# A change to a kernel

A Trainium2 kernel in raw Bass. Each change is traced through the code before it is run; then its result is given, and at the end why.

## The inputs

The reference program's inputs, by name, type and shape:

~~~text
x: float32 [4, 256, 256]
ctx_1024: float32 [4, 256, 128]
L0_attn_wq: float32 [512, 256]
L0_attn_wk: float32 [128, 256]
L0_attn_wv: float32 [64, 256]
L0_attn_wo: float32 [256, 256]
L0_attn_lambda_q1: float32 [8]
L0_attn_lambda_k1: float32 [8]
L0_attn_lambda_q2: float32 [8]
L0_attn_lambda_k2: float32 [8]
L0_xattn_Wq: float32 [128, 128]
L0_xattn_bq: float32 [128]
L0_xattn_Wk: float32 [128, 128]
L0_xattn_bk: float32 [128]
L0_ffn_norm1_w: float32 [256]
L0_ffn_norm2_w: float32 [256]
L0_ffn_wq: float32 [256, 2048]
L0_ffn_wk: float32 [256, 512]
L0_ffn_wv: float32 [256, 512]
L0_ffn_wo: float32 [2048, 256]
L0_ffn_gate_w: float32 [256, 8]
L0_ffn_w1: float32 [8, 256, 512]
L0_ffn_w3: float32 [8, 256, 512]
L0_ffn_w2: float32 [8, 512, 256]
~~~

## The kernel

This version passes the check below. Parts that the changes do not touch are left out, as marked.

~~~python
from contextlib import ExitStack
import math
import numpy as np
import concourse.bass as bass
from concourse import mybir
P = 128
B, T, D = 4, 256, 256
TT, DT = T // P, D // P
H1, G1, HD1 = 32, 8, 8
REP1 = H1 // G1
PTN = 5
SLOT = 64
# ... lines 13 to 17 left out
NTOK = B * T
NT = NTOK // P
LAMBDA_INIT = 0.8 - 0.6 * math.exp(-0.3 * 12)
# ... lines 21 to 24 left out
AX = mybir.AxisListType
# ... lines 26 to 29 left out
class Ring:
    def __init__(self, filled, emptied, uses):
        self.filled, self.emptied, self.half = filled, emptied, uses // 2
    def wait_empty(self, eng, b, u):
        eng.wait_ge(self.emptied[u % 2], b * self.half + u // 2 + 1)
    def wait_filled(self, eng, b, u):
        eng.wait_ge(self.filled[u % 2], b * self.half + u // 2 + 1)
    def wait_emptied(self, eng, b, u):
        eng.wait_ge(self.emptied[u % 2], b * self.half + u // 2 + 2)
S_PROJ, S_KT, S_QT, S_MAX, S_QT2, S_EXP, S_USES = 0, 2, 4, 8, 32, 36, 60
A_NAMES = ["q2", "k2", "energy"]
for _g in range(G1):
    A_NAMES += [("pv", _g)] + ([("turn_o", _g - 1)] if _g else [])
A_NAMES += [("turn_o", G1 - 1), "turn_att1", "wo1", "turn_att2", "turn_x1", "x_m"]
A_USE = {name: n for n, name in enumerate(A_NAMES)}
K_NAMES = ["turn_n1", ("v3", 0), ("v3", 1)] + [("p3", c) for c in range((G3 + H3) // 2)]
for _c in range(H3 // 2 + 2):
    K_NAMES += [("pv3", _c - 2)] if _c > 1 else []
    K_NAMES += [("s3", 2 * _c), ("s3", 2 * _c + 1)] if _c < H3 // 2 else []
# ... lines 49 to 54 stand in the diff
    order = [(FRONT, "ctx", 0), (BACK, "n1", 0), (FRONT, "max", 0), (BACK, "n1 scale", 0), (FRONT, "max", 1), (FRONT, "max", 2),
             (FRONT, "energy", 0), (FRONT, "exp2", 0)]
    projections = [("t1", 0), ("v3", 0), ("v3", 1)] + [("p3", c) for c in range((G3 + H3) // 2)]
    maxima = list(range(3, 24))
    while projections:
        order += [(BACK, *projections.pop(0))]
        order += [(FRONT, "max", maxima.pop(0)) for _ in range(min(2, len(maxima)))]
        if not maxima and (FRONT, "packmax", 0) not in order:
            order += [(FRONT, "packmax", 0)]
    order += [(FRONT, "qt2", 0), (FRONT, "qt2", 1)]
    for g in range(G1 + 1):
        order += [(FRONT, "sTa", g)] if g < G1 else []
        order += [(BACK, "pv3", g - 2)] if g > 1 else []
        order += [(BACK, "s3", g), (BACK, "e3", g), (FRONT, "sTb", g)] if g < G1 else []
        order += [(FRONT, "pv", g - 1)] if g else []
# ... lines 70 to 72 left out
    order += [(HEAD, "proj", 0), (BACK, "pv3", G1 - 1), (FRONT, "ot", G1 - 1), (BACK, "wo3", 0), (FRONT, "at", 0), (HEAD, "pack", 0), (BACK, "wo3", 1),
              (FRONT, "wo", 0), (HEAD, "kt", 0), (FRONT, "a2t", 0), (BACK, "wo3", 2), (HEAD, "pack", 1), (FRONT, "x1t", 0),
              (BACK, "wo3", 3), (FRONT, "xm", 0), (HEAD, "kt", 1), (BACK, "n2", 0), (HEAD, "qt", 0), (BACK, "t2", 0),
# ... lines 76 to 79 left out
def decoder_kernel(nc, x, xT, ctxT, w1qkv, w1o, lam, w2q, w2k, b2, nw, w3q, w3k, w3v, w3o, gate,
                   e1, e3, e2, rope1, rope3, out, dbg=None):
    ctx = ExitStack()
    with ctx:
        def sb(name, shape, dt=F32):
            return ctx.enter_context(nc.sbuf_tensor(name, shape, dt))
# ... lines 86 to 91 left out
        def sem(name):
            return ctx.enter_context(nc.semaphore(name))
        psS = ctx.enter_context(nc.psum_tensor("psS", [P, 2, 1024], F32))
        psA = ctx.enter_context(nc.psum_tensor("psA", [P, 2, 512], F32))
        psK = ctx.enter_context(nc.psum_tensor("psK", [P, 2, 512], F32))
        ident = sb("ident", [P, P])
        identb = sb("identb", [P, P], BF16)
        maskb = sb("maskb", [P, P], BF16)
# ... lines 100 to 116 left out
        ew, el, eh, w3, wo3, QK3 = room(
            [("ew", [P, 2, 3072])],
            [("el", [P, 2, 3072], F32R), ("eh", [P, 2, 3072], F32R)],
            [("w3", [P, DT, (H3 + 2 * G3) * HD3]), ("wo3", [P, H3, D]), ("QK3", [P, G3 + H3, T])])
# ... lines 121 to 144 left out
        x2 = sb("x2", [P, TT, D])
# ... lines 146 to 154 left out
        x2b = sb("x2b", [P, TT, D])
        xnb = sb("xnb", [P, TT, D])
# ... lines 157 to 164 left out
        mx3 = sb("mx3", [P, 2, 4])
        sm3 = sb("sm3", [P, 2, 4])
        rc3 = sb("rc3", [P, 2, 4])
        P3 = sb("P3", [P, 2, 2, 384])
        PT3 = sb("PT3", [P, 2, 384])
        O3 = QK3[:, G3:G3 + H3, :]
        n2T_dram = nc.dram_tensor("n2T_dram", (B, P, DT, T), F32, kind="Internal").ap()
        acc_dram = nc.dram_tensor("acc_dram", (B, P, TT, D), F32, kind="Internal").ap()
# ... lines 173 to 204 left out
        S = Ring([sem(f"S_filled{i}") for i in range(2)], [sem(f"S_emptied{i}") for i in range(2)], S_USES)
        A = Ring([sem(f"A_filled{i}") for i in range(2)], [sem(f"A_emptied{i}") for i in range(2)], len(A_NAMES))
        K = Ring([sem(f"K_filled{i}") for i in range(2)], [sem(f"K_emptied{i}") for i in range(2)], len(K_NAMES))
# ... lines 208 to 235 left out
        max3 = sem("max3")
# ... lines 237 to 259 left out
        psT = psS[:, :, :].bitcast(BF16)
        block = ctx.enter_context(nc.Block())
        @block.sync
        def _(sp):
            sp.dma_start(wqkv1[:], w1qkv.rearrange("(k p) n -> p k n", p=P)).then_inc(ld_w1, 16)
            sp.dma_start(rope1s[:], rope1.rearrange("(t p) c d -> p t c d", p=P)).then_inc(ld_w1, 16)
            def load_xT(b):
                sp.dma_start(xTs[:], xT[bass.ds(b, 1), :, :].rearrange("o (k p) t -> p (o k) t", p=P)).then_inc(ld_xT, 16)
            def load_ctx(b):
                sp.dma_start(cTs[:], ctxT[bass.ds(b, 1), :, :].rearrange("o p t -> p (o t)")).then_inc(ld_c, 16)
            def load_x(b):
                sp.dma_start(xs[:], x[bass.ds(b, 1), :, :].rearrange("o (k p) d -> p (o k) d", p=P)).then_inc(ld_x, 16)
            def load_next(b):
                for t in range(TT):
                    S.wait_emptied(sp, b - 1, S_PROJ + t)
                load_xT(b)
                A.wait_emptied(sp, b - 1, A_USE["k2"])
                load_ctx(b)
                A.wait_emptied(sp, b - 1, A_USE["wo1"])
                load_x(b)
# ... lines 280 to 286 stand in the diff
            sp.dma_start(wq2[:], w2q).then_inc(ld_w2, 16)
            sp.dma_start(wk2[:], w2k).then_inc(ld_w2, 16)
            sp.dma_start(b2s[:], b2).then_inc(ld_w2, 16)
            sp.dma_start(nws[:], nw).then_inc(ld_small, 16)
            sp.dma_start(lams[:], lam.partition_broadcast(P)).then_inc(ld_small, 16)
            load_x(0)
            sp.dma_start(wo1[:], w1o.rearrange("(k p) n -> p k n", p=P)).then_inc(ld_w1o, 16)
            sp.dma_start(rope3s[:], rope3).then_inc(ld_w3v, 16)
            sp.dma_start(wv3, w3v.rearrange("(k p) n -> p k n", p=P)).then_inc(ld_w3v, 16)
            sp.dma_start(wk3, w3k.rearrange("(k p) n -> p k n", p=P)).then_inc(ld_w3k, 16)
            sp.dma_start(wq3, w3q.rearrange("(k p) n -> p k n", p=P)).then_inc(ld_w3q, 16)
            sp.dma_start(wo3[:], w3o.rearrange("(k p) n -> p k n", p=P)).then_inc(ld_w3o, 16)
            sp.dma_start(gates[:], gate.rearrange("(k p) n -> p k n", p=P)).then_inc(ld_gate, 16)
            load_next(1)
            with sp.Fori(0, B - 2) as b:
                load_next(b + 2)
                spill(b)
            spill(B - 2)
            def load_expert(e, i):
                for w, lo, k in ((e1, 0, DT), (e3, 1024, DT), (e2, 2048, FT)):
                    sp.dma_start(ew[:, i, lo:lo + 1024].rearrange("p (k f) -> p k f", k=k),
                                 w[bass.ds(e, 1), :, :].rearrange("o (k p) f -> p (o k) f", p=P)).then_inc(ld_e[i], 16)
            A.wait_emptied(sp, B - 1, A_USE["x_m"])
            sp.wait_ge(spilled, 1 + 32 * (B - 1))
            for b in range(B - 1):
# ... lines 312 to 318 stand in the diff
                for i in range(2):
                    sp.wait_ge(Y_filled[1], ep * NT + (i - 1) * NT // 2)
                    load_expert(ep * 2 + i, i)
            for t in range(NT):
                sp.wait_ge(fin_ready, t + 1)
                sp.dma_start(out.rearrange("b (t p) d -> p (b t) d", p=P)[:, t, :], acc[:, t, :]).then_inc(stored, 16)
            sp.wait_ge(stored, 16 * NT)
        @block.tensor
        def _(pe):
            mm = pe.matmul
            def project1(b):
                pe.wait_ge(ld_xT, b * 16 + 16)
                for t in range(TT):
                    S.wait_empty(pe, b, S_PROJ + t)
                    for lo, n in ((0, 512), (512, 192)):
                        for k in range(DT):
                            last = mm(psS[:, t, lo:lo + n], xTs[:, k, t * P:(t + 1) * P], wqkv1[:, k, lo:lo + n],
                                      start=(k == 0), stop=(k == DT - 1))
                    last.then_inc(S.filled[t], 1)
            def queries2(b):
                pe.wait_ge(ld_c, b * 16 + 16)
                for name, w in (("q2", wq2), ("k2", wk2)):
                    u = A_USE[name]
                    A.wait_empty(pe, b, u)
                    mm(psA[:, u % 2, 0:T], w[:], cTs[:], start=True, stop=True).then_inc(A.filled[u % 2], 1)
            def energy2(b):
# ... lines 345 to 347 left out
                for n in range(TT):
                    last = mm(psA[:, u % 2, n * T:(n + 1) * T], q2T[:, 0, n * P:(n + 1) * P], q2T[:, 1, :], start=True, stop=True)
                last.then_inc(A.filled[u % 2], 1)
            def turn(b, u, src):
                S.wait_empty(pe, b, u)
                for j in range(16):
                    last = pe.transpose(psT[:, u % 2, j * P:(j + 1) * P], src(j), identb[:])
                last.then_inc(S.filled[u % 2], 1)
# ... lines 356 to 361 left out
            def max_scores(b, n):
                if n == 0:
                    for u in (S_MAX - 2, S_MAX - 1):
                        S.wait_emptied(pe, b, u)
# ... lines 366 to 368 left out
                S.wait_empty(pe, b, u)
                for j in range(j0, j0 + pairs):
                    w = 2 * keys
                    o = psS[:, u % 2, (j - j0) * w:(j - j0 + 1) * w].rearrange("p (a k) -> p a k", a=2)
                    g = (j * 2) // REP1
                    mm(o, QT[:, s * 16 + j, t * P:(t + 1) * P], KT[:, s * G1 + g, :, 0:keys],
                       start=(j - j0) * w % 512 == 0, stop=True, skip_group_check=True)
                    last = mm(o[:, :, keys - P:keys], identb[:], maskb[:].unsqueeze(1).broadcast_to([P, 2, P]),
                              start=False, stop=True, skip_group_check=True)
                last.then_inc(S.filled[u % 2], 1)
            mask2 = maskTb[:].unsqueeze(1).broadcast_to([P, 2, P])
            def scoresT(b, g):
                if g == 0:
                    for u in (S_QT2 + 2, S_QT2 + 3):
                        S.wait_emptied(pe, b, u)
                u = S_EXP + 3 * g
                for s in range(2):
                    S.wait_empty(pe, b, u + s)
                    for a in range(2):
                        o = psS[:, (u + s) % 2, a * 512:(a + 1) * 512].rearrange("p (j q) -> p j q", q=T)
                        mm(o, KT[:, s * G1 + g, a, 0:P], QT[:, s * 16 + 2 * g:s * 16 + 2 * g + 2, :], start=True, stop=True)
                        last = mm(o[:, :, 0:P], identb[:], mask2, start=False, stop=True, skip_group_check=True)
                    last.then_inc(S.filled[(u + s) % 2], 1)
            def scoresT_second(b, g):
                u = S_EXP + 3 * g + 2
                S.wait_empty(pe, b, u)
                for s in range(2):
                    for a in range(2):
                        o = psS[:, u % 2, s * 512 + a * T:s * 512 + (a + 1) * T]
                        mm(o, KT[:, s * G1 + g, a, P:T], QT[:, s * 16 + 2 * g:s * 16 + 2 * g + 2, P:T], start=True, stop=False)
                        last = mm(o, identb[:], mask2, start=False, stop=True)
                last.then_inc(S.filled[u % 2], 1)
            def values1(b, g):
# ... lines 402 to 404 left out
                for c in (1, 2):
                    S.wait_emptied(pe, b, S_EXP + 3 * g + c)
                for j in range(4):
                    s, a = j // 2, j % 2
                    mm(o[32 * j:32 * j + 32, :], Vx[:, 0, g, :], PT[:, (3 * g + s) % PTN, a * 512:(a + 1) * 512], start=True, stop=True)
                for j in range(4):
                    s, a = j // 2, j % 2
                    last = mm(o[32 * j:32 * j + 32, :].rearrange("p (j q) -> p j q", j=2)[:, :, P:T], Vx[:, 1, g, :],
                              PT[:, (3 * g + 2) % PTN, s * 512 + a * T:s * 512 + (a + 1) * T].rearrange("p (j q) -> p j q", j=2),
                              start=False, stop=True, skip_group_check=True)
                last.then_inc(A.filled[u % 2], 1)
            def turn_o(b, g):
# ... lines 417 to 421 left out
                last.then_inc(A.filled[u % 2], 1)
            def turn4(ring, ps, b, u, src):
                ring.wait_empty(pe, b, u)
                for k in range(DT):
                    for t in range(TT):
                        last = pe.transpose(ps[:, u % 2, k * T + t * P:k * T + (t + 1) * P], src[:, t, k * P:(k + 1) * P], ident[:])
                last.then_inc(ring.filled[u % 2], 1)
            def rows(b, u, rhs):
                A.wait_empty(pe, b, u)
                for t in range(TT):
                    for k in range(DT):
                        last = mm(psA[:, u % 2, t * D:(t + 1) * D], tT[:, k, t * P:(t + 1) * P], rhs[:, k, :],
                                  start=(k == 0), stop=(k == DT - 1))
                last.then_inc(A.filled[u % 2], 1)
            def front(b, step, n):
# ... lines 437 to 459 left out
                elif step == "at":
                    pe.wait_ge(attn1, b + 1)
                    turn4(A, psA, b, A_USE["turn_att1"], att1)
                elif step == "wo":
                    A.wait_emptied(pe, b, A_USE["turn_att1"])
                    rows(b, A_USE["wo1"], wo1)
                elif step == "a2t":
                    pe.wait_ge(att2_ready, b + 1)
                    turn4(A, psA, b, A_USE["turn_att2"], att2)
                elif step == "x1t":
                    pe.wait_ge(x1_ready, b + 1)
                    turn4(A, psA, b, A_USE["turn_x1"], x1)
                elif step == "xm":
                    A.wait_emptied(pe, b, A_USE["turn_att2"])
# ... lines 474 to 487 stand in the diff
                    w, n = (wk3, h) if h < G3 else (wq3, h - G3)
                    for k in range(DT):
                        last = mm(psK[:, u % 2, a * T:(a + 1) * T], w[:, k, n * P:(n + 1) * P], nT[:, k, :],
                                  start=(k == 0), stop=(k == DT - 1))
# ... lines 492 to 520 stand in the diff
                    o = psK[:, u % 2, a * T:(a + 1) * T]
                    mm(o, V3[:, 0, g * P:(g + 1) * P], PT3[:, a, 0:T], start=True, stop=True)
                    last = mm(o[:, P:T], V3[:, 1, g * P:(g + 1) * P], PT3[:, a, T:384], start=False, stop=True,
                              skip_group_check=True)
                last.then_inc(K.filled[u % 2], 1)
            def out3(b, n):
# ... lines 527 to 534 stand in the diff
                    last = mm(psK[:, u % 2, 0:D], O3[:, h, t * P:(t + 1) * P], wo3[:, h, :],
                              start=(h == 0), stop=(h == H3 - 1))
                if half:
                    last.then_inc(K.filled[u % 2], 1)
# ... lines 539 to 545 stand in the diff
                    heads3_project(b, n)
                elif step == "s3":
                    scores3(b, n)
                elif step == "pt3":
                    turn_p(b, n)
                elif step == "pv3":
                    values3(b, n)
                elif step == "wo3":
# ... lines 554 to 560 stand in the diff
                        back(b, step, n)
                    else:
                        front(b + 1 + which, step, n)
            pe.wait_ge(consts_made, 1)
            pe.wait_ge(ld_w1, 32)
            pe.wait_ge(ld_w2, 48)
            for which, step, n in [(0, *x[1:]) for x in ORDER if x[0] == HEAD] + [x for x in ORDER if x[0] != BACK]:
                if step == "wo":
                    pe.wait_ge(ld_w1o, 16)
                front(which, step, n)
            for weights, count in ((ld_w3v, 32), (ld_w3k, 16), (ld_w3q, 16), (ld_w3o, 16)):
                pe.wait_ge(weights, count)
            with pe.Fori(0, B - 2) as b:
                one_pass(b, ORDER)
            one_pass(B - 2, [x for x in ORDER if x[0] != HEAD])
# ... lines 576 to 583 stand in the diff
                              start=(k == 0), stop=(k == DT - 1))
            last.then_inc(lg_filled, 1)
            def product3(o, pairs):
                for n, (lh, ll, rh, rl) in enumerate(pairs):
                    mm(o, lh, rl, start=(n == 0), stop=False)
                    mm(o, ll, rh, start=False, stop=False)
                    last = mm(o, lh, rh, start=False, stop=(n == len(pairs) - 1))
                return last
            pe.wait_ge(n2_split, 2)
            with pe.Fori(0, E // 2) as ep:
                for i in range(2):
                    pe.wait_ge(w_split, ep * 2 + i + 1)
                    for f in range(FT):
                        for c in range(2):
                            pe.wait_ge(U_read[c], ep * 8 + 4 * i + f + 1)
                            pe.wait_ge(hid_ready[c], ep * 8 + 4 * i + f + 1)
                            for w, half, filled in ((0, slice(0, 512), U_filled), (1, slice(512, 1024), W_filled)):
                                product3(psS[:, c, half],
                                         [(ehs[i][w][:, k, f * P:(f + 1) * P], els[i][w][:, k, f * P:(f + 1) * P],
                                           n2h[:, k, c * 512:(c + 1) * 512], n2l[:, k, c * 512:(c + 1) * 512]) for k in range(DT)])\
                                    .then_inc(filled[c], 1)
# ... lines 605 to 612 left out
        def _(dve):
# ... lines 614 to 616 left out
            def link(ins):
                ins.then_inc(vec_step, 1)
                n_[0] += 1
                dve.wait_ge(vec_step, base[0] + n_[0])
            def rope1_products(b, t):
                if t:
                    dve.wait_ge(low1, b * TT + t)
                S.wait_filled(dve, b, S_PROJ + t)
                qk = psS[:, t, 0:640].rearrange("p (h d) -> p h d", d=HD1)
# ... lines 626 to 631 left out
                v.tensor_copy(Vx[:, t, :, 0:HD1], psS[:, t, 640:704].rearrange("p (g d) -> p g d", d=HD1)).then_inc(S.emptied[t], 1)
            def pack(b, t):
                v.memset(qpack[:, t, :, 48:51], 0.0)
                if t:
                    S.wait_filled(dve, b, S_KT)
                for parts, src, done in (((0, 3), hib, high1), ((3, 2), midb, mid1), ((5, 1), lob, low1)):
                    dve.wait_ge(done, b * TT + t + 1)
                    lo, k = parts
                    v.tensor_copy(qpack[:, t, :, lo * 8:(lo + k) * 8].rearrange("p h (c d) -> p h c d", c=k),
# ... lines 641 to 647 left out
            def evac_k(b, t):
                u = S_KT + t
                S.wait_filled(dve, b, u)
                src = psT[:, u % 2, :].rearrange("p (j q) -> p j q", q=P)
                v.tensor_copy(KT[0:64, :, 0, t * P:(t + 1) * P], src[0:64])
                v.tensor_copy(KT[64:128, :, 1, t * P:(t + 1) * P], src[64:128]).then_inc(S.emptied[u % 2], 1)
            def evac_q(b, u0, t):
                u = u0 + 2 * t
                S.wait_filled(dve, b, u)
                v.tensor_copy(QT[:, 0:16, t * P:(t + 1) * P],
                              psT[:, u % 2, :].rearrange("p (j q) -> p j q", q=P)).then_inc(S.emptied[u % 2], 1)
            def maxima1(b, n):
                u = S_MAX + n
                s, t, j0, pairs = MAX_STEPS[n]
                S.wait_filled(dve, b, u)
                v.tensor_reduce(negm[:, t, s * H1 + 2 * j0:s * H1 + 2 * (j0 + pairs)],
                                psS[:, u % 2, :].rearrange("p (h k) -> p h k", h=2 * pairs),
                                AX.X, ALU.max, negate=True).then_inc(S.emptied[u % 2], 1)
            def pack_maxima(b):
                S.wait_emptied(dve, b, S_MAX + 23)
# ... lines 668 to 673 left out
            def qk2_evacuate(b):
                for i, name in enumerate(("q2", "k2")):
                    u = A_USE[name]
                    A.wait_filled(dve, b, u)
                    v.tensor_scalar(q2T[:, i, :], psA[:, u % 2, 0:T], b2s[:, i:i + 1], None, ALU.add).then_inc(A.emptied[u % 2], 1)
            def energy_max(b):
                u = A_USE["energy"]
                A.wait_filled(dve, b, u)
                v.tensor_reduce(mx2[:], psA[:, u % 2, :].rearrange("p (n m) -> p n m", n=TT), AX.X, ALU.max, negate=True)\
# ... lines 683 to 687 left out
            def normalise1(b, g):
# ... lines 689 to 695 left out
                v.tensor_tensor(on1[:, i], o[:, :, :, 0:HD1], rs1[:, i].unsqueeze(3).broadcast_to([P, 4, 4, HD1]),
                                ALU.mult).then_inc(A.emptied[u % 2], 1)
# ... lines 698 to 704 left out
            def evac4(b, name, dst):
                u = A_USE[name]
                A.wait_filled(dve, b, u)
                v.tensor_copy(dst[:].rearrange("p k t -> p (k t)"), psA[:, u % 2, :]).then_inc(A.emptied[u % 2], 1)
            def layer_norm(b, name, res, dst, nth):
                u = A_USE[name]
                A.wait_filled(dve, b, u)
                v.tensor_tensor(dst[:], psA[:, u % 2, :].rearrange("p (t d) -> p t d", t=TT), res[:], ALU.add)\
                    .then_inc(A.emptied[u % 2], 1)
                A.wait_emptied(dve, b, u)
                for t in range(TT):
                    ins = v.bn_stats(bst[:, t, :], dst[:, t, :])
                link(ins)
                v.memset(idle_v[:], 0.0)
                for t in range(TT):
                    ins = v.bn_aggr(mv[:, t, :], bst[:, t, :])
                link(ins)
# ... lines 722 to 726 left out
            def front(b, step, n):
# ... lines 728 to 757 left out
                    evac4(b, "turn_att2", q2T)
                elif step == "x1t":
                    evac4(b, "turn_x1", tT)
                elif step == "xm":
                    dve.wait_ge(x2_read, b + 1)
                    layer_norm(b, "x_m", x1, x2, 1)
            def rms_norm(b, src, nth):
                for t in range(TT):
                    ins = v.tensor_tensor_reduce(xnb[:, t, :], src[:, t, :], src[:, t, :], 1.0, 0.0, ALU.mult, ALU.add,
                                                 sqb[:, t:t + 1])
                link(ins)
                v.tensor_scalar(varb[:], sqb[:], 1.0 / D, EPS, ALU.mult, ALU.add).then_inc(varb_ready, 1)
            def rms_scale(b, src, nth):
                dve.wait_ge(rstdb_ready, b * 2 + nth + 1)
                for t in range(TT):
                    last = v.tensor_scalar(xnb[:, t, :], src[:, t, :], rstdb[:, t:t + 1], None, ALU.mult)
                last.then_inc(xn_ready, 1)
            def turned_scaled(b, name, w, dst):
                u = K_USE[name]
                K.wait_filled(dve, b, u)
                for k in range(DT):
# ... lines 779 to 785 stand in the diff
                dve.wait_ge(swapped3, b * 10 + c + 1)
# ... lines 787 to 803 stand in the diff
                    turned_scaled(b, "turn_n1", 0, nT)
                elif step == "p3":
                    rope3_products(b, n)
# ... lines 807 to 818 stand in the diff
                    rms_scale(b, hb, 1)
                elif step == "t2":
                    turned_scaled(b, "turn_n2", 1, nT if final is None else n2T[:, :, final * T:(final + 1) * T])
            def one_pass(b, order):
                for which, step, n in order:
                    if which == BACK:
                        back(b, step, n)
                    else:
                        front(b + 1 + which, step, n)
            for start in (*S.emptied, *A.emptied, *K.emptied, *U_read, *hid_ready, *h_ready, *Y_added, summed3, x2_read, spilled):
                dve.sem_inc(start, 1)
            v.memset(KT[:], 0.0)
            v.memset(qpack[:], 0.0)
            v.memset(kpack[:], 0.0)
            v.memset(Vx[:], 0.0)
# ... lines 834 to 837 left out
            v.tensor_reduce(lamd[:], lamp[:], AX.X, ALU.add).then_inc(lam_dots, 1)
# ... lines 839 to 841 left out
            for a in range(2):
                ins = v.tensor_scalar(fac[:, 1, a:a + 1], lamd[:, 0:1], LAMBDA_INIT, 1.0 - LAMBDA_INIT, ALU.add, ALU.mult)
            link(ins)
# ... lines 845 to 850 left out
            for whole in (True, False):
                n_[0] = 0
                if whole:
                    with dve.Fori(0, B - 2) as b:
                        base[0] = b * VEC_STEPS + first
                        one_pass(b, ORDER)
                else:
                    base[0] = (B - 2) * VEC_STEPS + first
                    one_pass(B - 2, [x for x in ORDER if x[0] != HEAD])
                assert n_[0] == VEC_STEPS, n_[0]
            base[0] = (B - 1) * VEC_STEPS + first
            n_[0] = 0
            for which, step, n in ORDER:
                if which == BACK:
                    back(B - 1, step, n, final=B - 1)
# ... lines 866 to 870 left out
            link(v.tensor_copy(lg[:].rearrange("p t e -> p (t e)"), psK[:, 0, 0:NT * E]))
            for t in range(NT):
                ins = v.max(top[:, t, :], lg[:, t, :])
            link(ins)
            v.tensor_tensor(pr[:, 0, :], top[:, :, 1], top[:, :, 0], ALU.subtract).then_inc(top_diff, 1)
            for t in range(NT):
                ins = v.max_index(tix[:, t, :], top[:, t, :], lg[:, t, :])
            link(ins)
# ... lines 879 to 888 left out
            dve.wait_ge(ld_acc, 16 * (B - 1))
# ... lines 890 to 893 left out
            with dve.Fori(0, E // 2) as ep:
                for i in range(2):
                    for n in range(2 * FT):
# ... lines 897 to 900 left out
                        v.tensor_tensor(hid[:, c, :], sil[:, c, :], psS[:, c, 512:1024], ALU.mult).then_inc(hid_ready[c], 1)
# ... lines 902 to 911 left out
            for t in range(NT):
                ins = v.bn_stats(bstF[:, t, :], acc[:, t, :])
            link(ins)
            for t in range(NT):
                ins = v.bn_aggr(mvF[:, t, :], bstF[:, t, :])
            link(ins)
# ... lines 918 to 923 left out
        def _(act):
            a_ = nc.scalar
            def exp2(b):
                u = A_USE["energy"]
                act.wait_ge(att2_max, b + 1)
                for n in range(TT):
                    ins = a_.activation(att2[:, n, :], psA[:, u % 2, n * T:(n + 1) * T], ACT.Exp, bias=mx2[:, n:n + 1],
                                        accum_out=sm2[:, n:n + 1])
                ins.then_inc(A.emptied[u % 2], 1)
            def high_parts(b, t):
# ... lines 934 to 936 left out
                a_.copy(hib[:], rt1[:]).then_inc(high1, 1)
                act.wait_ge(rest1, b * TT + t + 1)
                a_.copy(midb[:], rt1[:]).then_inc(mid1, 1)
            def exp1(b, g, uses):
                for c in uses:
# ... lines 942 to 945 left out
                    S.wait_filled(act, b, u)
                    a_.activation(PT[:, (3 * g + c) % PTN, :], psS[:, u % 2, :], ACT.Exp, scale=HD1 ** -0.5).then_inc(S.emptied[u % 2], 1)
            def evac_q(b, u0, t):
                u = u0 + 2 * t + 1
                S.wait_filled(act, b, u)
                a_.copy(QT[:, 16:32, t * P:(t + 1) * P], psT[:, u % 2, :].rearrange("p (j q) -> p j q", q=P)).then_inc(S.emptied[u % 2], 1)
            def evac_o(b, g):
# ... lines 953 to 956 left out
                a_.copy(OT[:, g % 2, :], psA[:, u % 2, :]).then_inc(A.emptied[u % 2], 1)
            def front(b, step, n):
                if step == "exp2":
                    exp2(b)
                elif step == "pack":
                    high_parts(b, n)
                elif step == "sTa":
                    exp1(b, n, (0, 1))
                elif step == "sTb":
                    exp1(b, n, (2,))
                elif step == "qt":
                    evac_q(b, S_QT, n)
                elif step == "qt2":
                    evac_q(b, S_QT2, n)
# ... lines 971 to 981 stand in the diff
                q = psK[:, u % 2, :].rearrange("p (a t) -> p a t", a=2)
                a_.copy(rb[0:64, i], q[64:128])
                a_.copy(rb[64:128, i], q[0:64]).then_inc(swapped3, 1)
            def exp3(b, c):
# ... lines 986 to 1007 stand in the diff
                if step == "v3":
                    evac_v3(b, n)
                elif step == "p3":
                    swap3(b, n)
                elif step == "e3":
                    exp3(b, n)
                elif step == "pt3":
                    evac_p(b, 2 * n)
                    evac_p(b, 2 * n + 1)
                elif step == "pv3":
                    evac_o3(b, n)
            def one_pass(b, order):
                for which, step, n in order:
                    if which == BACK:
                        back(b, step, n)
                    else:
                        front(b + 1 + which, step, n)
            act.wait_ge(consts_made, 1)
            act.wait_ge(lam_dots, 1)
            a_.activation(lame[:], lamd[:], ACT.Exp).then_inc(lam_exp, 1)
            for which, step, n in [(0, *x[1:]) for x in ORDER if x[0] == HEAD] + [x for x in ORDER if x[0] != BACK]:
                front(which, step, n)
            with act.Fori(0, B - 2) as b:
                one_pass(b, ORDER)
            one_pass(B - 2, [x for x in ORDER if x[0] != HEAD])
            one_pass(B - 1, [x for x in ORDER if x[0] == BACK])
# ... lines 1034 to 1044 stand in the diff
            def high_part(ep, i, f, c):
                act.wait_ge(hid_ready[c], ep * 8 + 4 * i + f + 2)
                a_.copy(hTh[:, f, c * 512:(c + 1) * 512], hid[:, c, :]).then_inc(hid_high[c], 1)
            def expert(ep, i, more):
                for n in range(2 * FT):
                    f, c = n // 2, n % 2
                    act.wait_ge(U_filled[c], ep * 8 + 4 * i + f + 1)
                    act.wait_ge(hid_ready[c], ep * 8 + 4 * i + f + 1)
                    a_.activation(sil[:, c, :], psS[:, c, 0:512], ACT.Silu).then_inc(U_read[c], 1)
                    if n:
                        high_part(ep, i, (n - 1) // 2, (n - 1) % 2)
                high_part(ep, i, FT - 1, 1)
                if more:
                    high_weights(ep + i, 1 - i)
            with act.Fori(0, E // 2 - 1) as ep:
# ... lines 1060 to 1064 left out
        def _(pool):
            p_ = nc.gpsimd
            p_.memset(ident[:], 0.0)
            p_.memset(maskb[:], 0.0)
# ... lines 1069 to 1075 left out
            p_.affine_select(out=maskb[:], in_=maskb[:], compare_op=ALU.is_ge, fill=NEG, base=0,
# ... lines 1077 to 1081 left out
            p_.tensor_copy(identb[:], ident[:]).then_inc(consts_made, 1)
# ... lines 1083 to 1086 left out
                p_.tensor_tensor(rt1[:], rt1[:], hib[:], ALU.subtract).then_inc(rest1, 1)
                pool.wait_ge(mid1, b * TT + t + 1)
                p_.tensor_tensor(lob[:], rt1[:], midb[:], ALU.subtract).then_inc(low1, 1)
            def front(b, step, n):
                if step == "pack":
                    split1(b, n)
                elif step in ("wo", "xm"):
                    pool.wait_ge(var_ready, b * 2 + (step == "xm") + 1)
                    p_.tensor_tensor(rstd[:], var[:], neghalf[:], ALU.pow).then_inc(rstd_ready, 1)
            def back(b, step, n):
                if step in ("n1", "n2"):
                    pool.wait_ge(varb_ready, b * 2 + (step == "n2") + 1)
                    p_.tensor_tensor(rstdb[:], varb[:], neghalf[:], ALU.pow).then_inc(rstdb_ready, 1)
                elif step == "p3":
                    i = n % 2
# ... lines 1102 to 1114 stand in the diff
                    p_.tensor_tensor(P3[:, i, :, P:384], P3[:, i, :, P:384], rc3[:, i, 2:4].unsqueeze(2).broadcast_to([P, 2, T]),
                                     ALU.mult).then_inc(norm3, 1)
            def one_pass(b, order):
                for which, step, n in order:
                    if which == BACK:
                        back(b, step, n)
                    else:
                        front(b + 1 + which, step, n)
            for which, step, n in [(0, *x[1:]) for x in ORDER if x[0] == HEAD] + [x for x in ORDER if x[0] != BACK]:
                front(which, step, n)
            with pool.Fori(0, B - 2) as b:
                one_pass(b, ORDER)
            one_pass(B - 2, [x for x in ORDER if x[0] != HEAD])
            one_pass(B - 1, [x for x in ORDER if x[0] == BACK])
            def low_weights(e, i):
# ... lines 1130 to 1137 left out
def kernel(**inputs):
# ... lines 1139 to 1151 left out
    s3 = _np.sin(a3)
    rope3 = (_np.stack([_np.tile(_np.cos(a3), (2, 1)), _np.concatenate([-s3, s3], 0)], 1) * HD3 ** -0.25).astype(f32)
# ... lines 1154 to 1175 left out
    args.append(nc.dram_tensor("out_0", (B, T, D), _mybir.dt.float32, kind="ExternalOutput").ap())
# ... lines 1177 to 1179 left out
~~~

## The check

Each version is built for the chip and then run in the instruction-level simulator with its race detector on. The run must end, and the outputs must be finite and agree with the reference within bounds. A version can fail by a data race, a semaphore race, a deadlock, NaN or inf, wrong values, a read of memory that it has not written, or a refusal by the build. The simulator fills memory that was never written with NaN and refuses most reads of bytes that still belong to an earlier tile. The race detector takes semaphore waits and drains, with what follows from them, as order. Queue order serves between TensorE's matmuls and transposes, except in the row-tile case below; on another engine it does not order a compute instruction's write after an earlier compute instruction's read, whatever the distance. It also counts as data races, when nothing orders them, two engines on one PSUM bank and 32-partition quadrant, reads included; two matmuls from different row tiles of one tiling mode into one bank and quadrant; and two Pool instructions in which different Q7 cores both read or both write the same 16 partitions, the cores being counted from each operand's start partition. A wait on an engine's compute instruction covers its earlier compute instructions. Most reads of SBUF or PSUM bytes last written under another tensor's name are refused, padding included.

## Change 1, to the kernel above

~~~diff
--- before.py
+++ after.py
@@ -49,6 +49,11 @@
     K_NAMES += [("turn_p", 2 * _c - 2), ("turn_p", 2 * _c - 1)] if 0 < _c <= H3 // 2 else []
 K_NAMES += [("wo3", 0), ("wo3", 1), "turn_n2"]
 K_USE = {name: n for n, name in enumerate(K_NAMES)}
+K_LAST = {name: n for n, name in enumerate(name for name in K_NAMES if name[0] != "s3")}
+def is_last(b):
+    return isinstance(b, int) and b == B - 1
+def k_use(b):
+    return K_LAST if is_last(b) else K_USE
 assert len(A_NAMES) % 2 == 0 and len(K_NAMES) % 2 == 0
 FRONT, HEAD, BACK = 0, 1, 2
 def pass_order():
@@ -280,7 +285,7 @@
             def spill(b):
                 sp.wait_ge(acc_ready, b + 1)
                 sp.dma_start(acc_dram[bass.ds(b, 1), :, :, :].rearrange("o p t d -> p (o t) d"), x2b[:]).then_inc(spilled, 16)
-                K.wait_emptied(sp, b, K_USE["turn_n2"])
+                K.wait_emptied(sp, b, k_use(b)["turn_n2"])
                 sp.dma_start(n2T_dram[bass.ds(b, 1), :, :, :].rearrange("o p k t -> p (o k) t"), nT[:]).then_inc(spilled, 16)
             load_xT(0)
             load_ctx(0)
@@ -312,7 +317,7 @@
                 sp.dma_start(n2T[:, :, b * T:(b + 1) * T], n2T_dram[b, :, :, :]).then_inc(ld_n2T, 16)
                 sp.dma_start(acc[:, b * TT:(b + 1) * TT, :], acc_dram[b, :, :, :]).then_inc(ld_acc, 16)
             for c in (8, 9):
-                K.wait_emptied(sp, B - 1, K_USE["p3", c])
+                K.wait_emptied(sp, B - 1, k_use(B - 1)["p3", c])
             load_expert(0, 0)
             load_expert(1, 1)
             with sp.Fori(1, E // 2) as ep:
@@ -474,14 +479,14 @@
                     A.wait_emptied(pe, b, A_USE["turn_x1"])
                     rows(b, A_USE["x_m"], q2T)
             def values3_project(b, t):
-                u = K_USE["v3", t]
-                K.wait_emptied(pe, b, K_USE["turn_n1"])
+                u = k_use(b)["v3", t]
+                K.wait_emptied(pe, b, k_use(b)["turn_n1"])
                 K.wait_empty(pe, b, u)
                 for k in range(DT):
                     last = mm(psK[:, u % 2, :], nT[:, k, t * P:(t + 1) * P], wv3[:, k, :], start=(k == 0), stop=(k == DT - 1))
                 last.then_inc(K.filled[u % 2], 1)
             def heads3_project(b, c):
-                u = K_USE["p3", c]
+                u = k_use(b)["p3", c]
                 K.wait_empty(pe, b, u)
                 for a in range(2):
                     h = 2 * c + a
@@ -492,29 +497,38 @@
                 last.then_inc(K.filled[u % 2], 1)
             def scores3(b, c):
                 pe.wait_ge(summed3, b * 10 + 4 + c)
+                if is_last(b):
+                    S.wait_empty(pe, B, c)
                 for a in range(2):
                     h = 2 * c + a
-                    u = K_USE["s3", h]
-                    K.wait_empty(pe, b, u)
+                    if is_last(b):
+                        o = psS[:, c % 2, a * 512:a * 512 + 384]
+                    else:
+                        u = k_use(b)["s3", h]
+                        K.wait_empty(pe, b, u)
+                        o = psK[:, u % 2, 0:384]
                     q, k = QK3[:, G3 + h, :], QK3[:, h // REP3, :]
-                    o = psK[:, u % 2, 0:384]
                     mm(o[:, 0:P], q[:, 0:P], k[:, 0:P], start=True, stop=False)
                     mm(o[:, 0:P], identb[:], maskb[:], start=False, stop=True)
                     mm(o[:, P:384], q[:, P:T], k[:, :], start=True, stop=True)
-                    mm(o[:, T:384], identb[:], maskb[:], start=False, stop=True, skip_group_check=True).then_inc(K.filled[u % 2], 1)
+                    last = mm(o[:, T:384], identb[:], maskb[:], start=False, stop=True, skip_group_check=True)
+                    if not is_last(b):
+                        last.then_inc(K.filled[u % 2], 1)
+                if is_last(b):
+                    last.then_inc(S.filled[c % 2], 1)
             def turn_p(b, c):
                 pe.wait_ge(norm3, b * 8 + c + 1)
                 for a in range(2):
-                    u = K_USE["turn_p", 2 * c + a]
+                    u = k_use(b)["turn_p", 2 * c + a]
                     K.wait_empty(pe, b, u)
                     src = P3[:, c % 2, a, :]
                     for lo in (0, P, T):
                         last = pe.transpose(psK[:, u % 2, lo:lo + P], src[:, lo:lo + P], ident[:])
                     last.then_inc(K.filled[u % 2], 1)
             def values3(b, c):
-                u = K_USE["pv3", c]
+                u = k_use(b)["pv3", c]
                 for a in range(2):
-                    K.wait_emptied(pe, b, K_USE["turn_p", 2 * c + a])
+                    K.wait_emptied(pe, b, k_use(b)["turn_p", 2 * c + a])
                 K.wait_empty(pe, b, u)
                 for a in range(2):
                     g = (2 * c + a) // REP3
@@ -527,8 +541,8 @@
                 t, half = n // 2, n % 2
                 if n == 0:
                     for c in (H3 // 2 - 2, H3 // 2 - 1):
-                        K.wait_emptied(pe, b, K_USE["pv3", c])
-                u = K_USE["wo3", t]
+                        K.wait_emptied(pe, b, k_use(b)["pv3", c])
+                u = k_use(b)["wo3", t]
                 if half == 0:
                     K.wait_empty(pe, b, u)
                 for h in range(half * H3 // 2, (half + 1) * H3 // 2):
@@ -539,7 +553,7 @@
             def back(b, step, n):
                 if step == "t1":
                     pe.wait_ge(xn_ready, 2 * b + 1)
-                    turn4(K, psK, b, K_USE["turn_n1"], xnb)
+                    turn4(K, psK, b, k_use(b)["turn_n1"], xnb)
                 elif step == "v3":
                     values3_project(b, n)
                 elif step == "p3":
@@ -554,7 +568,7 @@
                     out3(b, n)
                 elif step == "t2":
                     pe.wait_ge(xn_ready, 2 * b + 2)
-                    turn4(K, psK, b, K_USE["turn_n2"], xnb)
+                    turn4(K, psK, b, k_use(b)["turn_n2"], xnb)
             def one_pass(b, order):
                 for which, step, n in order:
                     if which == BACK:
@@ -576,8 +590,8 @@
             one_pass(B - 1, [x for x in ORDER if x[0] == BACK])
             pe.wait_ge(ld_n2T, 16 * (B - 1))
             pe.wait_ge(ld_gate, 16)
-            for u in (len(K_NAMES) - 2, len(K_NAMES) - 1):
-                K.wait_emptied(pe, B - 1, u)
+            for name in (("wo3", TT - 1), "turn_n2"):
+                K.wait_emptied(pe, B - 1, k_use(B - 1)[name])
             for t in range(NT):
                 for k in range(DT):
                     last = mm(psK[:, 0, t * E:(t + 1) * E], n2T[:, k, t * P:(t + 1) * P], gates[:, k, :],
@@ -779,7 +793,7 @@
                     last = v.tensor_scalar(dst[:, k, :], psK[:, u % 2, k * T:(k + 1) * T], nws[:, w, k:k + 1], None, ALU.mult)
                 last.then_inc(K.emptied[u % 2], 1)
             def rope3_products(b, c):
-                u, i = K_USE["p3", c], c % 2
+                u, i = k_use(b)["p3", c], c % 2
                 K.wait_filled(dve, b, u)
                 if c >= 2:
                     dve.wait_ge(summed3, b * 10 + c)
@@ -787,17 +801,22 @@
                 v.tensor_tensor(ra[:, i], psK[:, u % 2, :].rearrange("p (a t) -> p a t", a=2),
                                 rope3s[:, 0, :].unsqueeze(1).broadcast_to([P, 2, T]), ALU.mult).then_inc(K.emptied[u % 2], 1)
             def maxima3(b, c):
-                for a in range(2):
-                    K.wait_filled(dve, b, K_USE["s3", 2 * c + a])
-                v.tensor_reduce(mx3[:, c % 2, 0:2], psK[:, :, 0:P], AX.X, ALU.max, negate=True)
-                v.tensor_reduce(mx3[:, c % 2, 2:4], psK[:, :, P:384], AX.X, ALU.max, negate=True).then_inc(max3, 1)
+                if is_last(b):
+                    S.wait_filled(dve, B, c)
+                    banks = psS[:, c % 2, :].rearrange("p (a k) -> p a k", a=2)
+                else:
+                    for a in range(2):
+                        K.wait_filled(dve, b, k_use(b)["s3", 2 * c + a])
+                    banks = psK
+                v.tensor_reduce(mx3[:, c % 2, 0:2], banks[:, :, 0:P], AX.X, ALU.max, negate=True)
+                v.tensor_reduce(mx3[:, c % 2, 2:4], banks[:, :, P:384], AX.X, ALU.max, negate=True).then_inc(max3, 1)
             def back(b, step, n, final=None):
                 if step == "n1":
                     dve.wait_ge(x2_ready, b + 1)
                     dve.wait_ge(spilled, b * 32 + 1)
+                    rms_norm(b, x2, 0)
                     v.tensor_copy(x2b[:], x2[:]).then_inc(x2_read, 1)
                     dve.wait_ge(x2_read, b + 2)
-                    rms_norm(b, x2b, 0)
                 elif step == "n1 scale":
                     rms_scale(b, x2b, 0)
                 elif step == "t1":
@@ -807,12 +826,12 @@
                 elif step == "s3":
                     maxima3(b, n)
                 elif step == "wo3" and n % 2:
-                    u = K_USE["wo3", n // 2]
+                    u = k_use(b)["wo3", n // 2]
                     K.wait_filled(dve, b, u)
                     v.tensor_tensor(hb[:, n // 2, :], psK[:, u % 2, 0:D], x2b[:, n // 2, :], ALU.add).then_inc(K.emptied[u % 2], 1)
                 elif step == "n2":
                     for t in range(TT):
-                        K.wait_emptied(dve, b, K_USE["wo3", t])
+                        K.wait_emptied(dve, b, k_use(b)["wo3", t])
                     rms_norm(b, hb, 1)
                     v.tensor_tensor(x2b[:] if final is None else acc[:, final * TT:(final + 1) * TT, :], hb[:], x2b[:], ALU.add)\
                         .then_inc(acc_ready, 1)
@@ -971,11 +990,11 @@
                 elif step == "pv":
                     evac_o(b, n)
             def evac_v3(b, t):
-                u = K_USE["v3", t]
+                u = k_use(b)["v3", t]
                 K.wait_filled(act, b, u)
                 a_.copy(V3[:, t, :], psK[:, u % 2, :]).then_inc(K.emptied[u % 2], 1)
             def swap3(b, c):
-                u, i = K_USE["p3", c], c % 2
+                u, i = k_use(b)["p3", c], c % 2
                 K.wait_filled(act, b, u)
                 if c >= 2:
                     act.wait_ge(summed3, b * 10 + c)
@@ -986,22 +1005,29 @@
                 i = c % 2
                 act.wait_ge(max3, b * 8 + c + 1)
                 if c >= 2:
-                    K.wait_filled(act, b, K_USE["turn_p", 2 * c - 3])
+                    K.wait_filled(act, b, k_use(b)["turn_p", 2 * c - 3])
                 for a in range(2):
-                    u = K_USE["s3", 2 * c + a]
+                    if is_last(b):
+                        bank, scores = a, psS[:, c % 2, a * 512:a * 512 + 384]
+                    else:
+                        bank = k_use(b)["s3", 2 * c + a] % 2
+                        scores = psK[:, bank, 0:384]
                     for t, (lo, hi) in enumerate(((0, P), (P, 384))):
-                        ins = a_.activation(P3[:, i, a, lo:hi], psK[:, u % 2, lo:hi], ACT.Exp,
-                                            bias=mx3[:, i, 2 * t + u % 2:2 * t + u % 2 + 1],
+                        ins = a_.activation(P3[:, i, a, lo:hi], scores[:, lo:hi], ACT.Exp,
+                                            bias=mx3[:, i, 2 * t + bank:2 * t + bank + 1],
                                             accum_out=sm3[:, i, 2 * t + a:2 * t + a + 1])
-                    ins.then_inc(K.emptied[u % 2], 1)
+                    if not is_last(b):
+                        ins.then_inc(K.emptied[bank], 1)
+                if is_last(b):
+                    ins.then_inc(S.emptied[c % 2], 1)
             def evac_p(b, h):
-                u = K_USE["turn_p", h]
+                u = k_use(b)["turn_p", h]
                 K.wait_filled(act, b, u)
                 if h >= 2:
-                    K.wait_filled(act, b, K_USE["pv3", h // 2 - 1])
+                    K.wait_filled(act, b, k_use(b)["pv3", h // 2 - 1])
                 a_.copy(PT3[:, h % 2, :], psK[:, u % 2, 0:384]).then_inc(K.emptied[u % 2], 1)
             def evac_o3(b, c):
-                u = K_USE["pv3", c]
+                u = k_use(b)["pv3", c]
                 K.wait_filled(act, b, u)
                 a_.copy(O3[:, 2 * c:2 * c + 2, :], psK[:, u % 2, :].rearrange("p (a t) -> p a t", a=2)).then_inc(K.emptied[u % 2], 1)
             def back(b, step, n):
@@ -1034,11 +1060,11 @@
             def high_weights(ep, i):
                 act.wait_ge(ld_e[i], ep * 48 + 48)
                 a_.copy(eh[:, i, :], ew[:, i, :]).then_inc(w_high, 1)
-            K.wait_filled(act, B - 1, K_USE["wo3", TT - 1])
+            K.wait_filled(act, B - 1, k_use(B - 1)["wo3", TT - 1])
             high_weights(0, 0)
             act.wait_ge(ld_n2T, 16 * (B - 1))
             a_.copy(n2h[:, :, 0:NTOK - T], n2T[:, :, 0:NTOK - T]).then_inc(n2_high, 1)
-            K.wait_emptied(act, B - 1, K_USE["turn_n2"])
+            K.wait_emptied(act, B - 1, k_use(B - 1)["turn_n2"])
             a_.copy(n2h[:, :, NTOK - T:NTOK], n2T[:, :, NTOK - T:NTOK]).then_inc(n2_high, 1)
             act.wait_ge(top_diff, 1)
             a_.activation(pr[:, 1, :], pr[:, 0, :], ACT.Exp).then_inc(top_exp, 1)
@@ -1102,13 +1128,16 @@
                     pool.wait_ge(swapped3, b * 10 + n + 1)
                     p_.tensor_tensor(rb[:, i], rb[:, i], rope3s[:, 1, :].unsqueeze(1).broadcast_to([P, 2, T]), ALU.mult)\
                         .then_inc(sined3, 1)
-                    K.wait_emptied(pool, b, K_USE["p3", n])
+                    K.wait_emptied(pool, b, k_use(b)["p3", n])
                     pool.wait_ge(sined3, b * 10 + n + 1)
                     p_.tensor_tensor(QK3[:, 2 * n:2 * n + 2, :], ra[:, i], rb[:, i], ALU.add).then_inc(summed3, 1)
                 elif step == "e3":
                     i = n % 2
-                    for a in range(2):
-                        K.wait_emptied(pool, b, K_USE["s3", 2 * n + a])
+                    if is_last(b):
+                        S.wait_emptied(pool, B, n)
+                    else:
+                        for a in range(2):
+                            K.wait_emptied(pool, b, k_use(b)["s3", 2 * n + a])
                     p_.tensor_tensor(rc3[:, i, :], sm3[:, i, :], neg1[:], ALU.pow).then_inc(rec3, 1)
                     pool.wait_ge(rec3, b * 8 + n + 1)
                     p_.tensor_tensor(P3[:, i, :, 0:P], P3[:, i, :, 0:P], rc3[:, i, 0:2].unsqueeze(2).broadcast_to([P, 2, P]), ALU.mult)
~~~

### Trace

1. The diff in order:
- Module level: adds `K_LAST` (K_NAMES without "s3"), `is_last`, `k_use`.
- Sync: `spill` and the wait before `load_expert` use `k_use`.
- PE: `values3_project`, `heads3_project`, `turn_p`, `values3`, `out3` and `back` use `k_use`. `scores3` writes psS on the S ring at batch index B in the last pass. The waits before the gate matmul are named.
- DVE: `rope3_products` and `wo3`/`n2` use `k_use`. `maxima3` reads psS in the last pass. Step "n1" runs `rms_norm` on x2 before the copy to x2b.
- ACT: `evac_v3`, `swap3`, `evac_p`, `evac_o3` use `k_use`. `exp3` reads psS and increments `S.emptied` in the last pass. The tail waits are renamed.
- Pool: "p3" uses `k_use`. "e3" waits on `S.emptied` in the last pass.

2. Sizes. `b * 10` and `b * 8` give ten p3 steps and eight score steps, so H3 = 16, G3 = 4. K_NAMES: 1 + 2 + 10 = 13, then 8 pv3 + 16 s3 + 16 turn_p = 40, then 3, total 56, so `half` = 28. K_LAST has 40 names: turn_n1 0, v3 1 and 2, p3 c at 3+c, turn_p 0/1 at 13/14, pv3 c at 15+3c, turn_p 2c/2c+1 at 13+3c/14+3c, wo3 37/38, turn_n2 39. Each step keeps its relative place.

3. Base of the last pass. Passes 0, 1, 2 use all 56 names, which gives 3 × 28 = 84 per parity, exactly `b * self.half` at b = 3. Use 13 (turn_p 0) waits `emptied[1] >= 84+6+1 = 91`: start 1, plus 84, plus odd uses 1, 3, 5, 7, 9, 11 = 91. It closes. Last: turn_n2 needs 84+19+2 = 105 = 1+84+20 odd uses, and wo3 1 needs 105 on the even side. Both parities are covered before `psK[:, 0, ...]` is written.

4. Does every engine agree on which pass is last? PE, ACT and Pool call `one_pass(B - 1, ...)`, DVE calls `back(B - 1, ..., final=B - 1)`, all with the int 3. In `Fori`, b is not an int, so K_USE is taken; `B - 2` is an int but unequal. `spill` reaches at most B-2. All agree.

5. S ring at index B. S_USES = 60, half 30, and four batches of FRONT and HEAD give 120 per parity. `S.wait_empty(pe, B, 0)` needs `emptied[0] >= 121` = 1 + 120, so use 58 of batch 3 is emptied. c = 1 needs `emptied[1] >= 121`, use 59. c = 2 needs 122, after exp3(0). c = 7 needs 124, after exp3(5). DVE waits `filled[c%2] >= 120 + c//2 + 1`, met by the one increment per c after a = 1. PE completes matmuls in program order, so a = 0 is covered. Pool waits 120 + n//2 + 2, met by exp3(n). Could exp3(n+2) meet Pool's wait instead? It waits for `turn_p` 2n+1, which needs `norm3` of n, so no.

6. Banks. psS[:, i, :] is 4096 bytes, two 2 KiB banks. `a * 512:a * 512 + 384` stays in one. The start=True matmul on P:384 clears the bank's bits, but 0:P is finished by then; the final mask matmul adds on T:384, whose bits the preceding matmul has set. The Trainium skill's PSUM page gives exactly this rule. The values are sound.

7. DVE and ACT on the same bank? ACT's `act.wait_ge(max3, b * 8 + c + 1)` follows the second reduce, which covers the first. PE rewrites that half only after `S.emptied`, which follows `max3`. While they read half c%2, PE fills the other half. No collision.

8. Indexing. `banks` is [P, 2, 512]; the reduces write mx3 0:2 and 2:4 in order of a. ACT takes `2 * t + bank` with bank = a. In earlier passes bank is the psK parity and `banks = psK`. Both match. `accum_out` still goes by a, which rc3 uses. The operands are VectorE and ScalarE reads of PSUM, both legal; Pool's "e3" touches only sm3, neg1, rc3 and P3.

9. Reuse of small buffers without the K waits of s3. mx3[i] at c+2: DVE waits S.filled, PE waited S.emptied from exp3(c); closed. For c = 0 and 1 the preceding readers are exp3(B-2, 6) and (B-2, 7). ACT has e3 6 before use 58 and e3 7 before use 59, and those empties gate PE. P3[i] and sm3[i]: ACT waits `K.wait_filled(turn_p 2c-3)`, PE waited norm3 of c-2, and Pool had read sm3 by then. rc3[i]: Pool's own read at c must finish before its write at c+2; norm3 of c, turn_p, exp3(c+2), S.emptied make that chain. Closed.

10. Does PE now run ahead over QK3? scores3(c) waits `summed3 >= 30 + 4 + c`: start 1, plus 30, plus p3 steps 0 to 2+c. Rows G3+2c and G3+2c+1 come from p3 step 2+c. O3 overlays those rows, but `evac_o3(c)` waits pv3 c, which PE issues after scores3(c). Closed.

11. Can the shorter K order cycle? K_NAMES gives the PE order pv3 g-2, s3 g, turn_p of g-1. The order's pt3 line is in left-out lines 70 to 72. PE's turn_p 2c waits for turn_p 2c-1 (ACT, previous trip); turn_p 2c+1 waits for pv3 c-1, which `evac_p(2c)` also waits to be filled, and 12+3c lies before 13+3c. `exp3(g)` waits only for max3 of g and turn_p 2g-3. PE's scores3(g) waits for exp3(g-2). No cycle.

12. "n1" reordering. `x2_ready` covered the whole x2 for the former copy, so it covers `rms_norm(b, x2, 0)`. xnb's earlier reader, the turn_n2 transposes, was waited for in "t2"; sqb and varb are released by `rstdb_ready`. Could the next layer_norm overwrite x2 under these reads? It waits `x2_read >= b + 1`; the increment is now on the copy after them, and a wait on an engine's compute instruction covers its earlier compute instructions. x2b is overwritten only after `spilled`, and `rms_scale` reads it after `x2_read >= b + 2`. The number of `link` calls is unchanged. The input values are identical.

13. Tail. `load_expert` waits p3 8 and 9 at 11 and 12, the same numbers as before. `high_weights(0, 0)` waits wo3 1 filled, `filled[0] >= 104`, after the last O3 reads. Expert matmuls write psS: PE has waited norm3 for all eight c, each behind exp3's reads and max3. Lines 866 to 870 and 1130 to 1137 are left out; no printed line there uses the old numbering.

14. Weighing. No fault was met. The riskiest new access is PE's write of psS in `scores3` at index B, against batch 3's exponentials and the expert phase. `S.wait_empty(pe, B, c)` closes the first and `pe.wait_ge(norm3, ...)` the second. The next is the direct read of x2, closed by `x2_read` on the later copy. The forecast is that the version passes.

Verdict before the run: it passes the check (chance of passing: 90 in 100).

### Result

The version deadlocked.

~~~text
DeadlockException: Deadlock detected!
simulate(): machine quiescent with 55 timeline(s) still parked — deadlock:
  core 0 I-3390: parked on SemWait { wait: SyncWait { sync_type: semaphore, id: 126, ant_name: Some("K_emptied1"), wait_mode: sem_ge_imm, wait_value: Some(105), wait_reg: None }, receive_overhead_ns: 29 }
  core 0 I-5169: parked on SemWait { wait: SyncWait { sync_type: semaphore, id: 124, ant_name: Some("K_filled1"), wait_mode: sem_ge_imm, wait_value: Some(112), wait_reg: None }, receive_overhead_ns: 7 }
[cut]
~~~

## Trying a fix

The printed part of the message, cut after two of 55 parked timelines, shows one wait for `K_filled1` at 112 and another for `K_emptied1` at 105. In the last pass `turned_scaled` still takes `u = K_USE[name]`, so "turn_n2" is use 55 and its wait is 84 + 27 + 1 = 112. The change made `turn4` fill it as use 39 of `K_LAST`: 40 uses give `K_filled1` only 84 + 20 = 104. DVE therefore never empties the bank, and the waits through `k_use` for 84 + 19 + 2 = 105 stay parked as well. "turn_n1" is use 0 in both tables, so only "turn_n2" shows the slip. The repair must give this reader the pass's own numbering; every other printed K use already has it, so the lookup itself is the place.

~~~diff
--- before.py
+++ after.py
@@ -788,5 +788,5 @@
                 last.then_inc(xn_ready, 1)
             def turned_scaled(b, name, w, dst):
-                u = K_USE[name]
+                u = k_use(b)[name]
                 K.wait_filled(dve, b, u)
                 for k in range(DT):
~~~

DVE now waits for `K_filled1` at 84 + 19 + 1 = 104, which the "turn_n2" transposes reach, and its increment takes `K_emptied1` from 104 to 105. Both uses are odd, so the bank read stays the same. Loop passes still take `K_USE`. No count or space total changes. The remaining risk is a fault in the tail that the deadlock hid, likely in left-out lines 866 to 870 if anywhere; the printed tail waits agree with `K_LAST`. Chance of passing: 92 in 100.

The patched version passed the check.

The run confirms that the one-line patch cures the fault and that the waits behind it are released; the patched version was not run on a chip. It adds no order beyond the intended one and gives up no overlap and no part of the change. The forecast's mention of left-out lines 866 to 870 was a guess; the run reached no fault there. No other printed place needs mending.

## Why change 1 failed

The deciding rule is in the code: `wait_filled` computes a count, and the producers must reach it. Before the change PE and DVE both took use 55 for "turn_n2", and 28 odd fills brought the count exactly to the value that DVE awaited. The message does not say whether PE or ACT, which both await that slot's release, is I-3390. A chip would be harmed too: the Trainium skill, under debugging hangs, lists an unsatisfiable semaphore wait as a cause (not run).

The trace in hindsight. Step 4 stopped short. It asked whether every engine agrees on the last pass, checked only the value of `b` handed over, and closed with "All agree", which is true of `b` but not of the table that each helper reads. Step 1 had listed for DVE only `rope3_products`, `wo3`/`n2`, `maxima3` and "n1"; `turned_scaled` was examined by no step, and step 12 only mentions the wait in "t2".

The "t2" branch calls it with "turn_n2", and step 2 had already put that name at 39 in K_LAST against a total of 56. Forming DVE's wait beside the fills that PE makes would have shown the hang.

Step 3 found that turn_n2's release needs 105 but did not ask whether DVE's increment is ever reached, so its 20 odd uses count one release that never comes. Step 14's "No fault was met" and its forecast fall with it. Step 13's "no printed line there uses the old numbering" looked only at the tail. Step 11's "No cycle" is not contradicted: a search for cycles does not find a count that no producer reaches. The recounted numbers of steps 2, 3 and 5 stand.

To carry over. When a change renumbers the uses of a ring through a new lookup, search the whole kernel for every remaining use of the old table, unchanged helpers included, and compare each wait's value with the count that its producer reaches at that use.
